# A change to a kernel

A Trainium2 kernel in raw Bass. Each change is traced through the code before it is run; then its result is given, and at the end why.

## The inputs

From the reference program:

~~~python
kernel_name = 'mk_decoder_preln_d2_seqx_r8_2d64e8'
~~~

The reference program's inputs, by name, type and shape:

~~~text
x: float32 [32, 64, 128]
ctx_512: float32 [32, 64, 64]
itok_BxS2xS_0_7: int32 [32, 64, 64]
L0_attn_wq: float32 [128, 128]
L0_attn_bq: float32 [128]
L0_attn_wk: float32 [128, 128]
L0_attn_bk: float32 [128]
L0_attn_wv: float32 [128, 128]
L0_attn_bv: float32 [128]
L0_attn_wo: float32 [128, 128]
L0_attn_bo: float32 [128]
L0_xattn_Wq: float32 [128, 1024]
L0_xattn_Wk: float32 [64, 1024]
L0_xattn_Wv: float32 [64, 1024]
L0_xattn_Wo: float32 [1024, 128]
L0_xattn_bo: float32 [128]
L0_ffn_W1: float32 [128, 32]
L0_ffn_b1: float32 [32]
L0_ffn_W2: float32 [32, 8]
L0_ffn_b2: float32 [8]
L0_ffn_Wa: float32 [8, 128, 512]
L0_ffn_Wb: float32 [8, 512, 128]
L1_attn_Wq: float32 [128, 128]
L1_attn_Wk: float32 [128, 128]
L1_attn_Wv: float32 [128, 128]
L1_attn_Wo: float32 [128, 128]
L1_attn_norm_w: float32 [16]
L1_xattn_proj_in: float32 [8, 256, 128]
L1_xattn_proj_out: float32 [8, 128, 256]
L1_ffn_Wr: float32 [128, 16]
L1_ffn_br: float32 [16]
L1_ffn_W1: float32 [16, 128, 512]
L1_ffn_W3: float32 [16, 128, 512]
L1_ffn_W2: float32 [16, 512, 128]
L1_ffn_gamma: float32 [16, 128]
L1_ffn_beta: float32 [16, 128]
~~~

## The kernel

This version passes the check below. Parts that the changes do not touch are left out, as marked.

~~~python
from contextlib import ExitStack
import numpy as np
import concourse.bass as bass
from concourse import mybir
from concourse.alu_op_type import AluOpType as ALU
ACT = mybir.ActivationFunctionType
AX = mybir.AxisListType
F32 = mybir.dt.float32
I32 = mybir.dt.int32
U32 = mybir.dt.uint32
F32R = mybir.dt.float32r
B, S, D = 32, 64, 128
P = 128
T = B * S // P
EPS = 1e-5
# ... lines 16 to 20 left out
H1, D1 = 8, 16
EX, FX = 8, 256
E1, F1, K1 = 16, 512, 2
SLOTS = (K1 * B * S + E1 * (P - 1)) // P
CAP = T * P
SPARE_ROW = E1 * CAP
IDLE = K1 * B * S
CONST_WIDTHS = [P, P + H0, H1, P, P, E1, SLOTS, E1, K1 * T, 1]
G = 4
GROUPS = T // G
WHOLE = -(-((GROUPS - 1) * G * P * K1 - E1 * (P - 1)) // P)
PIECE = 2
PIECES = T // PIECE
# ... lines 34 to 43 stand in the diff
    def on(self, instruction):
        instruction.then_inc(self.sem, self.unit)
        self.n += self.unit
        return self.n
# ... lines 48 to 57 left out
def build(nc, a, out):
# ... lines 59 to 61 left out
    ctx = ExitStack()
    with ctx:
        def sem(name):
            return ctx.enter_context(nc.semaphore(name))
        def sb(name, shape, dt=F32, at=None):
            return (at or ctx).enter_context(nc.sbuf_tensor(name, shape, dt))
        def twice(name, shape, dt=F32, at=None):
            return [sb(f"{name}{u}", shape, dt, at) for u in range(2)]
# ... lines 70 to 76 stand in the diff
        consts = sb("consts", [P, a["consts"].shape[1]])
        cut = iter(np.cumsum([0] + CONST_WIDTHS).tolist())
        ident, same_head0, head_of1, causal, before, ids, slot_start, first_rows, places_of, idle_place = (
            consts[:, c:c + w] for c, w in zip(cut, CONST_WIDTHS))
        neghalf = sb("neghalf", [P, H1])
        hT = twice("hT", [P, P])
        o_tok, oT = twice("o_tok", [P, D]), twice("oT", [P, P])
        norm_sets = [tuple(twice(f"{name}_{k}_", [P, w]) for name, w in (("h", D), ("stat", 6), ("mv", 2), ("ve", 1), ("rstd", 1)))
# ... lines 85 to 87 left out
        narrow_mem = sb("narrow_mem", [P, 2 * E0 * F0])
        wza = narrow_mem[:, 0:E0 * F0].rearrange("p (e f) -> p e f", e=E0)
        wzb = narrow_mem[:, E0 * F0:].rearrange("p (e c d) -> p e c d", e=E0, d=D)
# ... lines 91 to 97 stand in the diff
        ghid = twice("ghid", [P, C0, G * P])
        wz = ExitStack()
        wza_high, wza_low = sb("wza_high", [P, E0 * F0], at=wz), sb("wza_low", [P, E0 * F0], at=wz)
        w1 = ExitStack()
        wq0, wkv0, wo0 = sb("wq0", [P, D], at=w1), sb("wkv0", [P, 2 * D], at=w1), sb("wo0", [P, D], at=w1)
        bq0, bkv0, bo0 = sb("bq0", [P, 1], at=w1), sb("bkv0", [P, 2 * D], at=w1), sb("bo0", [P, D], at=w1)
        wqk, wvo, box = sb("wqk", [P, JX, P], at=w1), sb("wvo", [P, JX, D], at=w1), sb("box", [P, D], at=w1)
        q_exps, q_pos, qf, k_exps, k_pos, kf = (twice(n, [P, P], at=w1) for n in ("q_exps", "q_pos", "qf", "k_exps", "k_pos", "kf"))
        kvb, kvsum = twice("kvb", [P, 2 * D + H0], at=w1), twice("kvsum", [P, 2, D + H0], at=w1)
        den = twice("den", [P, H0], at=w1)
        w1a = ExitStack()
        wqT, wkT, wvT = (sb(n, [P, JX, P], at=w1a) for n in ("wqT", "wkT", "wvT"))
        wox = sb("wox", [P, JX, D], at=w1a)
        w1a.close()
        w2 = ExitStack()
        qx, prT, ov = (twice(n, [P, JX, P], at=w2) for n in ("qx", "prT", "ov"))
        pr = twice("pr", [P, HX, S], at=w2)
        ctxT, ctxd = twice("ctxT", [P, 2, P], at=w2), twice("ctxd", [P, 2, P], at=w2)
        top, tot = twice("top", [P, HX], at=w2), twice("tot", [P, HX], at=w2)
# ... lines 117 to 119 left out
        rh, zl, one = sb("rh", [R0, B], at=w3), sb("zl", [B, E0], at=w3), sb("one", [B, 1], at=w3)
        best, share0 = sb("best", [B, 8], at=w3), sb("share0", [B, K0, S], at=w3)
        best_at, best_atf, zone_start = sb("best_at", [B, 8], U32, at=w3), sb("best_atf", [B, 8], at=w3), sb("zone_start", [B, 8], at=w3)
        hots0, both0 = sb("hots0", [B, K0, E0], at=w3), sb("both0", [B, E0], at=w3)
        size0_i = sb("size0_i", [B, E0], I32, at=w3)
        size0, end0, ones0 = sb("size0", [B, E0], at=w3), sb("end0", [B, E0], at=w3), sb("ones0", [B, B], at=w3)
        half_at, halves, row_start = sb("half_at", [B, K0], at=w3), sb("halves", [B, 7, E1], at=w3), sb("row_start", [B, 1], at=w3)
        in_half = sb("in_half", [B, K0, 7 * E1], at=w3)
        zslot_row, zslot_zone = sb("zslot_row", [1, ZHALVES], U32, at=w3), sb("zslot_zone", [1, ZSLOTS], U32, at=w3)
        zslot_w = sb("zslot_w", [P, ZSLOTS], at=w3)
        zx = twice("zx", [P, 2, P], at=w3)
        zhid, zhidT = twice("zhid", [P, F0], at=w3), twice("zhidT", [P, C0, P], at=w3)
        zy, YT = twice("zy", [P, D], at=w3), sb("YT", [P, B * S], at=w3)
# ... lines 133 to 135 left out
        wpi_high, wpi_low = sb("wpi_high", [P, EX, FX]), sb("wpi_low", [P, EX, FX])
        rows = twice("rows", [P, G, K1, D + 1])
# ... lines 138 to 149 left out
        hT4 = chosen[:].rearrange("p t s -> p (t s)")[:, 0:G * P].bitcast(F32).rearrange("p (t n) -> p t n", t=G)
        size, end, gap, size_i = sb("size", [1, E1]), sb("end", [1, E1]), sb("gap", [1, E1]), sb("size_i", [1, E1], I32)
        slot_ef = sb("slot_ef", [1, SLOTS])
# ... lines 153 to 162 stand in the diff
        places, answer_at = sb("places", [P, SLOTS], at=w6), twice("answer_at", [P, 1], U32, at=w6)
        aside, gb = twice("aside", [P, 1], at=w6), twice("gb", [P, 2 * D], at=w6)
        w6.close()
        silu = [t[:, 0, :] for t in ghid]
        prodT = [t[:, 1, :].rearrange("p (c n) -> p c n", n=P) for t in ghid]
# ... lines 168 to 170 left out
        a_ld, t_ld = Tally(sem("causal_weights_loaded"), 16), Tally(sem("router1_loaded"), 16)
        zones_ld, ens_ld = Tally(sem("zone_weights_loaded"), 16), Tally(sem("ensemble_weights_loaded"), 16)
# ... lines 173 to 175 left out
        filled = Tally(sem("filled"))
# ... lines 177 to 195 left out
        z_back, z_streamed = sem("z_back"), sem("z_streamed")
        gate_step = sem("gate_step")
        n1 = Norm(stream_norms, 2 * T, norm_sets[0], bank[0][:, 0:P], lambda n: norm_sets[0][0][n % 2][:], lambda n: hT[n % 2][:])
# ... lines 199 to 207 stand in the diff
        r_rooted, r_turned, r_moved = sem("r_rooted"), sem("r_turned"), sem("r_moved")
        r_step = Tally(sem("route_step"))
        rows_in, affine_in = [sem(f"rows_in{u}") for u in range(2)], [sem(f"affine_in{u}") for u in range(2)]
# ... lines 211 to 217 left out
        def run(step, n, count=T):
            if 0 <= n < count:
                step(n)
# ... lines 221 to 225 left out
        def norm_moments(z, n):
# ... lines 227 to 229 left out
            DVE.bn_stats(z.stat[n % 2][:], X[:, n, :]).then_inc(z.moments, 1)
        def norm_gather(z, n):
            DVE.wait_ge(z.moments, 3 * (z.base + n) + 1)
            if n > 1:
                DVE.wait_ge(z.normed, z.base + n - 1)
            DVE.bn_aggr(z.mv[n % 2][:], z.stat[n % 2][:]).then_inc(z.moments, 1)
        def norm_invert(z, n):
            DVE.wait_ge(z.moments, 3 * (z.base + n) + 2)
            if n > 1:
                DVE.wait_ge(z.root, z.base + n - 1)
            DVE.tensor_scalar(z.ve[n % 2][:], z.mv[n % 2][:, 1:2], EPS, None, ALU.add).then_inc(z.moments, 1)
        def norm_root(z, n):
            POOL.wait_ge(z.moments, 3 * (z.base + n + 1))
            if n > 1:
                POOL.wait_ge(z.normed, z.base + n - 1)
            POOL.tensor_tensor(z.rstd[n % 2][:], z.ve[n % 2][:], neghalf[:, 0:1], ALU.pow).then_inc(z.root, 1)
        def norm_apply(z, n):
# ... lines 247 to 250 left out
            DVE.tensor_scalar(z.h_of(n), X[:, n, :], z.mv[n % 2][:, 0:1], z.rstd[n % 2][:, 0:1],
                              ALU.subtract, ALU.mult).then_inc(z.normed, 1)
        def norm_turn(z, n):
            PE.wait_ge(z.normed, z.base + n + 1)
            if n > 0:
                PE.wait_ge(z.moved, z.base + n)
            PE.transpose(z.turn, z.h_of(n), ident).then_inc(z.turned, 1)
        def norm_move(z, n):
# ... lines 259 to 265 stand in the diff
            first_ld.on(SP.dma_start(wq0[:], a["L0_attn_wq"]))
            first_ld.on(SP.dma_start(wkv0[:, 0:D], a["L0_attn_wk"]))
# ... lines 268 to 273 left out
            first_ld.on(ACTE.dma_start(bo0[:], row(a["L0_attn_bo"])))
        def pool_first():
# ... lines 276 to 281 stand in the diff
            cx_ld.on(SP.dma_start(wqT[:], a["L0_xattn_WqT"].rearrange("(j p) n -> p j n", p=P)))
            cx_ld.on(SP.dma_start(wox[:], a["L0_xattn_Wo"].rearrange("(j p) n -> p j n", p=P)))
            cx_ld.on(SP.dma_start(box[:], row(a["L0_xattn_bo"])))
            SP.wait_ge(filled.sem, zeroed)
# ... lines 286 to 291 left out
            r_ld.on(SP.dma_start(rb1[:], a["L0_ffn_b1"].rearrange("(n o) -> n o", o=1)))
            r_ld.on(SP.dma_start(rb2[:], row(a["L0_ffn_b2"], B)))
# ... lines 294 to 300 stand in the diff
            t_ld.on(SP.dma_start(br[:], row(a["L1_ffn_br"])))
            g_ld.on(SP.dma_start(chosen[:], a["itok_tokens"].rearrange("(t p) k -> p t k", p=P)))
# ... lines 303 to 305 left out
            ens_ld.on(SP.dma_start(wpi[:], a["proj_inT"]))
            ens_ld.on(SP.dma_start(wpo[:].rearrange("p e c i -> p (e c) i"), a["proj_outT"].rearrange("e (c p) i -> p (e c) i", p=P)))
# ... lines 308 to 315 left out
        def lin_sums(n):
# ... lines 317 to 321 left out
            for b in range(2):
                rows_b = slice(b * S, b * S + S)
                PE.matmul((bank[3], bank[7])[b][:, 0:D + H0], kf[u][rows_b, :], kvb[u][rows_b, D:], start=True, stop=True).then_inc(sums_made, 1)
        def lin_apply(n):
# ... lines 326 to 330 left out
            PE.matmul(bank[4][0:S, 0:D + H0], qf[u][:, 0:S], kvsum[u][:, 0, :], start=True, stop=True)
            PE.matmul(bank[4][S:P, 0:D + H0], qf[u][:, S:P], kvsum[u][:, 1, :], start=True, stop=True).then_inc(applied, 1)
        def lin_turn(n):
# ... lines 334 to 336 left out
            PE.transpose(bank[5][:, 0:P], o_tok[n % 2][:], ident).then_inc(o_turned0, 1)
        def lin_out(n):
# ... lines 339 to 341 left out
            PE.matmul(bank[6][:, 0:P], oT[n % 2][:], wo0[:], start=True, stop=True).then_inc(projected0, 1)
        def tensor_linear():
            PE.wait_ge(filled.sem, filled.n)
# ... lines 345 to 372 left out
        def lin_mask(n):
# ... lines 374 to 377 left out
            for b in range(2):
                DVE.tensor_tensor(kvsum[u][:, b, :], (bank[3], bank[7])[b][:, 0:D + H0], same_head0, ALU.mult).then_inc(sums_masked, 1)
# ... lines 380 to 385 left out
        def lin_invert(n):
            DVE.wait_ge(divided0, 3 * n + 1)
            DVE.reciprocal(den[n % 2][:], den[n % 2][:]).then_inc(divided0, 1)
        def lin_divide(n):
            u = n % 2
            DVE.wait_ge(divided0, 3 * n + 2)
            DVE.tensor_tensor(o_tok[u][:].rearrange("p (h e) -> p h e", h=H0), bank[4][:, 0:D].rearrange("p (h e) -> p h e", h=H0),
                              den[u][:].unsqueeze(2).to_broadcast([P, H0, DH0]), ALU.mult).then_inc(divided0, 1)
        def lin_stream(n):
            DVE.wait_ge(projected0, n + 1)
            DVE.wait_ge(n0_added, n + 1)
            DVE.tensor_tensor(X[:, n, :], X[:, n, :], bank[6][:, 0:P], ALU.add).then_inc(streamed0, 1)
# ... lines 398 to 401 left out
        def vector_linear():
            DVE.wait_ge(filled.sem, filled.n)
# ... lines 404 to 421 left out
        def lin_turn_move(n):
# ... lines 423 to 425 left out
            ACTE.activation(oT[n % 2][:], bank[5][:, 0:P], ACT.Copy).then_inc(o_moved0, 1)
# ... lines 427 to 436 left out
        def scalar_linear():
            ACTE.wait_ge(filled.sem, filled.n)
# ... lines 439 to 445 left out
        def lin_add(n):
            POOL.wait_ge(n0.normed, n0.base + n + 1)
            POOL.tensor_tensor(X[:, n, :], X[:, n, :], bo0[:], ALU.add).then_inc(n0_added, 1)
        def pool_linear():
            POOL.wait_ge(filled.sem, filled.n)
# ... lines 451 to 469 left out
        def scalar_fold():
            ends(ACTE, 1)
            ACTE.wait_ge(folded, JX)
            for k in range(2):
                ACTE.activation(wvo[:, 4 * k:4 * k + 4, :], bank[2 + k][:].rearrange("p (j n) -> p j n", j=4), ACT.Copy).then_inc(fold_moved_a, 1)
# ... lines 475 to 507 left out
        def cross_mix(n):
# ... lines 509 to 511 left out
            for b in range(2):
                PE.matmul(bank[4 + b][:], ctxd[u][:, b, :], prT[u][:, :, b * S:(b + 1) * S], start=True, stop=True).then_inc(mixed, 1)
# ... lines 514 to 520 left out
        def cross_norm_turn(n):
            if n >= ZONE_LAG:
                PE.wait_ge(nz_lowered, n - ZONE_LAG + 1)
                PE.wait_ge(nz_pooled, n - ZONE_LAG + 1)
            norm_turn(nx, n)
        def zone_norm_turn(n):
            PE.wait_ge(nx.moved, nx.base + min(n + ZONE_LAG, T))
# ... lines 528 to 542 left out
        def cross_shift(n):
            u = n % 2
            for k in range(2):
# ... lines 546 to 550 left out
                DVE.tensor_reduce(top[u][:, heads], s, AX.X, ALU.max).then_inc(shifted, 1)
# ... lines 552 to 554 left out
        def cross_share(n):
            u = n % 2
            for k in range(2):
# ... lines 558 to 561 left out
                DVE.tensor_reduce(tot[u][:, heads], pr[u][:, heads, :], AX.X, ALU.add).then_inc(summed, 1)
                DVE.wait_ge(summed, 4 * n + 2 * k + 1)
                DVE.reciprocal(tot[u][:, heads], tot[u][:, heads]).then_inc(summed, 1)
        def cross_stream(n):
            DVE.wait_ge(projectedx, n + 1)
            DVE.wait_ge(nx_added, n + 1)
            DVE.tensor_tensor(X[:, n, :], X[:, n, :], bank[7][:, 0:D], ALU.add).then_inc(streamedx, 1)
# ... lines 569 to 579 left out
        def zone_lower(n):
            DVE.wait_ge(nz.moved, nz.base + n + 1)
            DVE.tensor_tensor(HT_low[:, n, :].bitcast(F32R), nz.turn, HT[:, n, :], ALU.subtract).then_inc(nz_lowered, 1)
            DVE.tensor_reduce(pooled[:, 2 * n:2 * n + 2], nz.turn.rearrange("p (b n) -> p b n", b=2), AX.X, ALU.add).then_inc(nz_pooled, 1)
        def zone_round(n):
            part = slice(n * ZONE_PART, (n + 1) * ZONE_PART)
            DVE.tensor_copy(wza_high[:, part].bitcast(F32R), narrow_mem[:, part]).then_inc(wza_rounded, 1)
# ... lines 587 to 608 left out
        def cross_raise(n):
            for k in range(2):
                heads = slice(8 * k, 8 * k + 8)
                ACTE.wait_ge(shifted, 4 * n + 2 * k + 2)
                ACTE.activation(pr[n % 2][:, heads, :], pr[n % 2][:, heads, :], ACT.Exp, scale=DX ** -0.5).then_inc(raised, 1)
        def cross_turn_move(n):
            for k in range(2):
# ... lines 616 to 618 left out
                ACTE.activation(prT[n % 2][:, 4 * k:4 * k + 4, :], bank[4 + k][:].rearrange("p (j n) -> p j n", j=4),
                                ACT.Copy).then_inc(p_moved, 1)
        def cross_mix_move(n):
            for b in range(2):
# ... lines 623 to 625 left out
                ACTE.activation(ov[n % 2][:, :, b * S:(b + 1) * S], bank[4 + b][:].rearrange("p (j n) -> p j n", j=JX),
                                ACT.Copy).then_inc(mix_moved, 1)
        def cross_query_move(n):
            for k in range(2):
# ... lines 630 to 632 left out
                ACTE.activation(qx[n % 2][:, 4 * k:4 * k + 4, :], bank[k][:].rearrange("p (j n) -> p j n", j=4),
                                ACT.Copy).then_inc(q_moved, 1)
# ... lines 635 to 644 left out
        def cross_add(n):
            POOL.wait_ge(nx.normed, nx.base + n + 1)
            POOL.tensor_tensor(X[:, n, :], X[:, n, :], box[:], ALU.add).then_inc(nx_added, 1)
        def zone_add(n):
            POOL.wait_ge(nz.normed, nz.base + n + 1)
            POOL.tensor_tensor(X[:, n, :], X[:, n, :], norm_sets[1][0][n % 2][:], ALU.add).then_inc(nz_added, 1)
        def cross_weigh(n):
            u = n % 2
            for k in range(2):
                heads = slice(8 * k, 8 * k + 8)
                POOL.wait_ge(summed, 4 * n + 2 * k + 2)
                POOL.tensor_tensor(pr[u][:, heads, :], pr[u][:, heads, :],
                                   tot[u][:, heads].unsqueeze(2).to_broadcast([P, 8, S]), ALU.mult).then_inc(shared, 1)
        def zone_remainder(n):
            part = slice(n * ZONE_PART, (n + 1) * ZONE_PART)
            POOL.wait_ge(wza_rounded, n + 1)
            POOL.tensor_tensor(wza_low[:, part].bitcast(F32R), narrow_mem[:, part], wza_high[:, part], ALU.subtract).then_inc(wza_lowered, 1)
# ... lines 662 to 689 left out
        def sync_cross():
            ends(SP, 2)
            SP.wait_ge(filled.sem, filled.n)
# ... lines 693 to 724 left out
        def zone_y_turn(n):
# ... lines 726 to 728 left out
            PE.transpose(bank[6 + n % 2][:, 0:P], zy[n % 2][:], ident).then_inc(z_y_turned, 1)
# ... lines 730 to 772 left out
        def zone_move(n):
# ... lines 774 to 776 left out
            ACTE.activation(zhidT[n % 2][:], bank[2 + n % 2][:].rearrange("p (c n) -> p c n", c=C0), ACT.Copy).then_inc(z_moved, 1)
        def zone_weigh(n):
# ... lines 779 to 781 left out
            ACTE.activation(zy[n % 2][:], bank[4 + n % 2][:, 0:D], ACT.Copy, scale=zslot_w[:, n:n + 1]).then_inc(z_weighed, 1)
        def scalar_zones():
# ... lines 784 to 786 left out
            ACTE.activation(rh[:], bank[6][0:R0, 0:B], ACT.Tanh, bias=rb1[:, 0:1], scale=1.0 / S).then_inc(z_tanh, 1)
# ... lines 788 to 797 left out
        def vector_zone_routes():
            z = z_step
            first3 = slice(0, K0)
            DVE.wait_ge(filled.sem, filled.n)
# ... lines 802 to 817 left out
            z.on(DVE.tensor_tensor(hots0[:], ids[0:B, 0:E0].unsqueeze(1).to_broadcast([B, K0, E0]),
                                   best_atf[:, first3].unsqueeze(2).to_broadcast([B, K0, E0]), ALU.is_equal))
            DVE.wait_ge(z.sem, z.n)
            z.on(DVE.tensor_reduce(both0[:], hots0[:].rearrange("b k e -> b e k"), AX.X, ALU.add))
# ... lines 822 to 824 left out
            z.on(DVE.tensor_scalar(zone_start[:], best_atf[:], float(F0), float((E0 - 1) * F0), ALU.mult, ALU.min))
# ... lines 826 to 832 left out
            z.on(DVE.tensor_tensor_scan(end0[:], ones0[:, 0:E0], size0[:], 0.0, ALU.mult, ALU.add))
# ... lines 834 to 838 left out
            z.on(DVE.tensor_tensor(hots0[:], hots0[:], end0[:].unsqueeze(1).to_broadcast([B, K0, E0]), ALU.mult))
            DVE.wait_ge(z.sem, z.n)
            z.on(DVE.tensor_reduce(half_at[:], hots0[:], AX.X, ALU.add))
            DVE.wait_ge(z_raised, 1)
            z.on(DVE.tensor_reduce(one[:], best[:, first3], AX.X, ALU.add))
            DVE.wait_ge(z.sem, z.n)
            z.on(DVE.reciprocal(one[:], one[:]))
            DVE.wait_ge(z.sem, z.n)
            z.on(DVE.tensor_tensor(in_half[:], halves[:].rearrange("b q r -> b (q r)").unsqueeze(1).to_broadcast([B, K0, 7 * E1]),
                                   half_at[:].unsqueeze(2).to_broadcast([B, K0, 7 * E1]), ALU.is_equal))
            z.on(DVE.tensor_scalar(share0[:], best[:, first3].unsqueeze(2).to_broadcast([B, K0, S]), one[:, 0:1], None, ALU.mult))
# ... lines 850 to 852 left out
            z.on(DVE.tensor_scalar(zslot_row[:], bank[4][0:1, 0:ZHALVES], float((B - 1) * S), None, ALU.min))
# ... lines 854 to 856 left out
        def zone_add_up(n, rows_at):
            DVE.wait_ge(z_y_turned, n + 1)
            for g in range(2):
                if n > 0 or g > 0:
                    DVE.wait_ge(z_added, 2 * n + g)
                there = bass.ds(rows_at[g], S)
                DVE.tensor_tensor(YT[:, there], YT[:, there], bank[6 + n % 2][:, g * S:(g + 1) * S], ALU.add).then_inc(z_added, 1)
        def gate_make(g, e, n):
            tiles = slice(g * G, (g + 1) * G)
            if n > 0:
                DVE.wait_ge(gate_step, 2 * n)
            DVE.scalar_tensor_tensor(out=picked[:], in0=chosen[:, tiles, :], scalar=float(e), in1=weight[:, tiles, :],
                                     op0=ALU.is_equal, op1=ALU.mult).then_inc(gate_step, 1)
            DVE.wait_ge(gate_step, 2 * n + 1)
            DVE.tensor_reduce(gate[:, tiles, e:e + 1], picked[:], AX.X, ALU.add).then_inc(gate_step, 1)
        def vector_zones():
# ... lines 873 to 875 left out
            DVE.wait_ge(filled.sem, filled.n)
            gates = [(g, e) for g in range(GROUPS) for e in range(E0)]
            for n in range(ZSLOTS + 3):
                if n >= 3:
                    rows_at = zone_numbers(DVE, mybir.EngineType.DVE, zslot_row, 2 * (n - 3), 2, (B - 1) * S)
# ... lines 881 to 884 left out
            for g in range(GROUPS):
                tiles = slice(g * G, (g + 1) * G)
                DVE.wait_ge(z_back, g + 1)
                DVE.tensor_tensor(X[:, tiles, :], X[:, tiles, :], bank[g][:].rearrange("p (t d) -> p t d", t=G), ALU.add).then_inc(z_streamed, 1)
            DVE.drain().then_inc(dve_end, 1)
        def zone_pick(n, rows_at):
            if n > 1:
                POOL.wait_ge(z_widened, n - 1)
            for g in range(2):
                POOL.tensor_copy(zx[n % 2][:, :, g * S:(g + 1) * S].bitcast(F32R),
                                 HT2[:, :, bass.ds(rows_at[g], S)].bitcast(F32R)).then_inc(z_picked, 1)
        def pool_zones():
# ... lines 897 to 902 stand in the diff
                rows_at = zone_numbers(POOL, mybir.EngineType.Pool, zslot_row, 2 * n, 2, (B - 1) * S)
                zone_pick(n, rows_at)
            POOL.drain().then_inc(pool_end, 1)
        def sync_zones():
            ends(SP, 3)
            SP.wait_ge(pad_made, 1)
            padded.on(SP.dma_start(a["routed_rows"].rearrange("(j p) d -> p j d", p=P),
                                   pad_row[:].unsqueeze(1).to_broadcast([P, SPARE_ROW // P + 1, D + 1])))
            ends(SP, 4)
# ... lines 912 to 918 stand in the diff
            if n > 0:
                PE.wait_ge(qkv_moved, 3 * n)
            PE.matmul(bank[1][:, 0:P], wqk1[:, 0, :], hT[u][:], start=True, stop=True)
            PE.matmul(bank[1][:, P:2 * P], wqk1[:, 1, :], hT[u][:], start=True, stop=True)
            PE.matmul(bank[1][:, 2 * P:3 * P], hT[u][:], wv1[:], start=True, stop=True).then_inc(qkv_made, 1)
        def causal_score(n):
            u = n % 2
# ... lines 926 to 951 stand in the diff
            norm_turn(n1, n)
        def ens_norm_turn(n):
            PE.wait_ge(n1.moved, n1.base + min(n + ENS_LAG, T))
            if n > 0:
                PE.wait_ge(ne_lowered, n)
            norm_turn(ne, n)
        def tensor_causal():
            ends(PE, 4)
# ... lines 960 to 1065 stand in the diff
            norm_move(n1, n)
        def causal_project_move(n):
            u = n % 2
# ... lines 1069 to 1113 stand in the diff
        counts = bank[6][:, G * E1:(2 * G + 1) * E1].rearrange("p (t e) -> p t e", t=G + 1)
        ranks, totals = counts[:, 0:G, :], counts[:, G, :]
        r_at = {}
        def flat(m):
            return m.rearrange("p t e -> p (t e)")
        def over_e(m):
            return m.unsqueeze(1).to_broadcast([P, G, E1])
        def ens_widen(g, e, n):
            for c in range(CX):
# ... lines 1123 to 1125 left out
                f, tiles = slice(c * P, (c + 1) * P), slice(g * G, (g + 1) * G)
                PE.matmul(up[:], wpi_high[:, e, f].bitcast(F32R), HT[:, tiles, :].bitcast(F32R), start=True, stop=False)
                PE.matmul(up[:], wpi_low[:, e, f].bitcast(F32R), HT[:, tiles, :].bitcast(F32R), start=False, stop=False)
                PE.matmul(up[:], wpi_high[:, e, f].bitcast(F32R), HT_low[:, tiles, :].bitcast(F32R), start=False, stop=True).then_inc(e_widened, 1)
        def ens_narrow(g, e, n):
# ... lines 1131 to 1134 left out
            for j in range(G):
                for c in range(CX):
                    m = PE.matmul(o[:, j * P:(j + 1) * P], ghid[e % 2][:, c, j * P:(j + 1) * P], wpo[:, e, c, :],
                                  start=(c == 0), stop=(c == CX - 1))
            m.then_inc(e_narrowed, 1)
        def route_turn(g):
            if g > 0:
                PE.wait_ge(r_moved, g)
            for t in range(G):
                PE.wait_ge(r_step.sem, r_at[g, "normed"] - G + 1 + t)
                m = PE.transpose(bank[7][:, t * P:(t + 1) * P], rows[g % 2][:, t, 0, 0:D], ident)
# ... lines 1146 to 1157 left out
        def tensor_ensemble():
            ends(PE, 5)
            PE.wait_ge(ens_ld.sem, ens_ld.n)
# ... lines 1161 to 1174 left out
        def ens_stream(g, e, n):
# ... lines 1176 to 1179 left out
            for j in range(G):
                t = g * G + j
                DVE.scalar_tensor_tensor(out=X[:, t, :], in0=o[:, j * P:(j + 1) * P], scalar=gate[:, t, e:e + 1], in1=X[:, t, :],
                                         op0=ALU.mult, op1=ALU.add).then_inc(e_streamed, 1)
        def route_begin(g):
# ... lines 1185 to 1188 left out
            for t in range(G):
                z.on(DVE.bn_stats(stat4[:, t, :], X[:, g * G + t, :]))
# ... lines 1191 to 1318 left out
        def route_move(g):
# ... lines 1320 to 1322 left out
            ACTE.activation(hT4, bank[7][:].rearrange("p (t n) -> p t n", t=G), ACT.Copy).then_inc(r_moved, 1)
        def route_copy(g):
# ... lines 1325 to 1327 left out
            ACTE.activation(rows[g % 2][:, :, 1, 0:D], rows[g % 2][:, :, 0, 0:D], ACT.Copy).then_inc(r_copied, 1)
        def scalar_ensemble():
            ends(ACTE, 5)
            ACTE.preload_act_table(ACT.Silu)
            for g in range(GROUPS):
                for e in range(EX):
                    n = g * EX + e
                    for c in range(CX):
# ... lines 1336 to 1338 left out
                        ACTE.activation(ghid[n % 2][:, c, :], bank[(n * CX + c) % 4][:], ACT.Relu).then_inc(e_raised, 1)
# ... lines 1340 to 1343 left out
        def route_root(g):
# ... lines 1345 to 1347 left out
            POOL.tensor_tensor(rstd4[:], ve4[:], neghalf[:, 0:G], ALU.pow).then_inc(r_rooted, 1)
# ... lines 1349 to 1370 left out
        def slot_turn(n):
# ... lines 1372 to 1377 left out
            PE.transpose(bank[2 * u][:, 0:P], xg[u][:, 0:D], ident).then_inc(x_turned, 1)
# ... lines 1379 to 1420 left out
        def slot_x_move(n):
# ... lines 1422 to 1424 left out
            ACTE.activation(hT[n % 2][:], bank[2 * (n % 2)][:, 0:P], ACT.Copy).then_inc(x_moved, 1)
# ... lines 1426 to 1432 left out
        def slot_hidden_move(n):
# ... lines 1434 to 1436 left out
            ACTE.activation(prodT[n % 2], bank[4][:].rearrange("p (c n) -> p c n", c=C1), ACT.Copy).then_inc(h_moved, 1)
# ... lines 1438 to 1446 left out
        def slot_note(n):
# ... lines 1448 to 1451 left out
            DVE.scalar_tensor_tensor(out=aside[u][:], in0=xg[u][:, D:], scalar=float(IDLE), in1=slot_start[:, n:n + 1],
                                     op0=ALU.is_ge, op1=ALU.mult).then_inc(noted, 1)
            DVE.wait_ge(noted, 2 * n + 1)
            DVE.tensor_tensor(places[:, n:n + 1], aside[u][:], xg[u][:, D:], ALU.add).then_inc(noted, 1)
        def slot_product(n):
            DVE.wait_ge(gated, n + 1)
            DVE.wait_ge(value_up, n + 1)
            DVE.tensor_tensor(silu[n % 2], silu[n % 2], bank[2 * (n % 2) + 1][:], ALU.mult).then_inc(product, 1)
        _, stat, mv, ve, rstd = norm_sets[1]
        def slot_moments(n):
# ... lines 1462 to 1470 left out
            DVE.tensor_scalar(ve[u][:], mv[u][:, 1:2], EPS, None, ALU.add).then_inc(y_moments, 1)
# ... lines 1472 to 1474 left out
            DVE.scalar_tensor_tensor(out=yn[u][:], in0=y, scalar=mv[u][:, 0:1], in1=gb[u][:, 0:D],
                                     op0=ALU.subtract, op1=ALU.mult).then_inc(y_centred, 1)
        def slot_finish(n):
# ... lines 1478 to 1480 left out
            DVE.scalar_tensor_tensor(out=yn[u][:], in0=yn[u][:], scalar=rstd[u][:, 0:1], in1=gb[u][:, D:2 * D],
                                     op0=ALU.mult, op1=ALU.add).then_inc(y_done, 1)
# ... lines 1483 to 1497 left out
        def slot_root(n):
# ... lines 1499 to 1502 left out
            POOL.tensor_tensor(rstd[u][:], ve[u][:], neghalf[:, 0:1], ALU.pow).then_inc(y_root, 1)
# ... lines 1504 to 1535 left out
        def slot_affine(n):
# ... lines 1537 to 1540 left out
            SP.dma_start(gb[u][:], a["gamma_beta"][bass.ds(e, 1), :].to_broadcast([P, 2 * D])).then_inc(affine_in[u], 16)
# ... lines 1542 to 1574 left out
        def vector_answers():
# ... lines 1576 to 1584 left out
            for i in range(PIECES):
                DVE.wait_ge(arrived[i].sem, 16)
                for k in range(K1):
                    for t in range(i * PIECE, (i + 1) * PIECE):
                        if k:
                            DVE.wait_ge(added, done - PIECE + 1)
                        DVE.scalar_tensor_tensor(out=X[:, t, :], in0=got[:, t, k, :], scalar=shares[:, k, t:t + 1], in1=X[:, t, :],
                                                 op0=ALU.mult, op1=ALU.add).then_inc(added, 1)
# ... lines 1593 to 1639 left out
~~~

## The check

Each version is built for the chip and then run in the instruction-level simulator with its race detector on. The run must end, and the outputs must be finite and agree with the reference within bounds. A version can fail by a data race, a semaphore race, a deadlock, NaN or inf, wrong values, a read of memory that it has not written, or a refusal by the build. The simulator fills memory that was never written with NaN and refuses most reads of bytes that still belong to an earlier tile.

## Change 1, to the kernel above

~~~diff
--- before.py
+++ after.py
@@ -34,10 +34,8 @@
 ZSLOTS = (K0 * B + E0) // 2
 ZHALVES = 2 * ZSLOTS
 C0, CX, C1 = F0 // P, FX // P, F1 // P
-ZONE_LAG, ENS_LAG = 5, 9
+ZONE_LAG, ENS_LAG = 5, 8
 ZONE_PART, ENS_PART = E0 * F0 // T, EX * FX // T
-W17 = H1 * (D1 + 1)
-PER_BANK = 3
 class Tally:
     def __init__(self, sem, unit=1):
         self.sem, self.unit, self.n = sem, unit, 0
@@ -70,7 +68,8 @@
         def row(src, parts=P):
             return src.rearrange("(o n) -> o n", o=1).to_broadcast([parts, src.shape[0]])
         PE, DVE, ACTE, POOL, SP = nc.tensor, nc.vector, nc.scalar, nc.gpsimd, nc.sync
-        bank = [ctx.enter_context(nc.psum_tensor(f"bank{k}", [P, 512], F32)) for k in range(8)]
+        banks = ctx.enter_context(nc.psum_tensor("banks", [P, 8, 512], F32))
+        bank = [banks[:, k, :] for k in range(8)]
         X = sb("X", [P, T, D])
         HT2 = sb("HT2", [P, 2, T * P])
         HT, HT_low = (HT2[:, k, :].rearrange("p (t n) -> p t n", t=T) for k in range(2))
@@ -91,7 +90,7 @@
         w2e = narrow_mem[:].rearrange("p (e d) -> p e d", d=D)
         wpi, wpo = sb("wpi", [P, EX, FX]), sb("wpo", [P, EX, CX, D])
         rw1, rw2, rb1, rb2 = sb("rw1", [P, R0]), sb("rw2", [R0, E0]), sb("rb1", [R0, 1]), sb("rb2", [B, E0])
-        wqk1, wv1, wo1, nw1 = sb("wqk1", [P, 2, D]), sb("wv1", [P, D]), sb("wo1", [P, D]), sb("nw1", [P, 1])
+        wqk1, wv1, wo1, nw1 = sb("wqk1", [P, 2, D]), sb("wv1", [P, D]), sb("wo1", [P, 2, D]), sb("nw1", [P, 1])
         wr, br = sb("wr", [P, E1]), sb("br", [P, E1])
         chosen, weight = sb("chosen", [P, T, S], I32), sb("weight", [P, T, CD])
         picked, gate = sb("picked", [P, G, S]), sb("gate", [P, T, EX])
@@ -153,10 +152,13 @@
         slot_e, slot_g, slot_row = (sb(n, [1, SLOTS], U32) for n in ("slot_e", "slot_g", "slot_row"))
         w4 = ExitStack()
         kT, qT = twice("kT", [P, P], at=w4), twice("qT", [P, P], at=w4)
-        by_head = [t[:].rearrange("p c n -> p (c n)").rearrange("p (k h n) -> p k h n", k=2, h=H1) for t in ghid]
-        qh, sm = [t[:, 0] for t in by_head], [t[:, 1] for t in by_head]
-        v1, o17 = twice("v1_", [P, H1, D1 + 1], at=w4), twice("o17_", [P, H1, D1 + 1], at=w4)
-        dn, sq, on = twice("dn", [P, H1], at=w4), twice("sq", [P, H1, D1], at=w4), twice("on", [P, H1, D1], at=w4)
+        v1 = [sb(f"v1_{u}", [P, H1, 2 * D1], at=w4) for u in range(3)]
+        in_hid = [t[:].rearrange("p c n -> p (c n)") for t in ghid]
+        q4, sm = [t[:, 0:4 * P].rearrange("p (s i) -> p s i", s=4) for t in in_hid], [t[:, 4 * P:8 * P].rearrange("p (h i) -> p h i", h=H1) for t in in_hid]
+        sq1, rt1 = ([t[:, k * P:(k + 2) * P].rearrange("p (b n) -> p b n", b=2) for t in in_hid] for k in (8, 10))
+        on1 = [t[:, 12 * P:14 * P].rearrange("p (r b i) -> p r b i", r=2, b=2) for t in in_hid]
+        pair_mean, causal_half = oT[0][:], o_tok[0][:, 0:S]
+        quarter_of, pairs_of, is_sum = (o_tok[0][:, S + 4 * k:S + 4 * k + 4] for k in range(3))
         w4.close()
         w6 = ExitStack()
         xg, yn = twice("xg", [P, D + 1], at=w6), twice("yn", [P, D], at=w6)
@@ -199,9 +201,10 @@
         ne = Norm(store_norms, T, norm_sets[1], bank[0][:, P:2 * P], lambda n: norm_sets[1][0][n % 2][:], lambda n: HT[:, n, :], rounds=True)
         ne_lowered = sem("ne_lowered")
         wo1_scaled = sem("wo1_scaled")
-        qkv_made, qkv_moved, spread, scored1, masked = (sem(n) for n in ("qkv_made", "qkv_moved", "spread", "scored1", "masked"))
-        mixed1, taken, divided1, rooted1, normed1 = (sem(n) for n in ("mixed1", "taken", "divided1", "rooted1", "normed1"))
-        o_turned1, o_moved1, projected1, streamed1 = (sem(n) for n in ("o_turned1", "o_moved1", "projected1", "streamed1"))
+        causal_made, qkv_made, qkv_moved, spread, scored1, masked = (sem(n) for n in (
+            "causal_made", "qkv_made", "qkv_moved", "spread", "scored1", "masked"))
+        mixed1, squared1, floored1, summed1, rooted1 = (sem(n) for n in ("mixed1", "squared1", "floored1", "summed1", "rooted1"))
+        inverted1, divided1, projected1, streamed1 = (sem(n) for n in ("inverted1", "divided1", "projected1", "streamed1"))
         wpi_rounded, wpi_lowered = sem("wpi_rounded"), sem("wpi_lowered")
         e_widened, e_raised, e_narrowed, e_streamed = (sem(n) for n in ("e_widened", "e_raised", "e_narrowed", "e_streamed"))
         rows_sent, r_scored, r_raised, r_ranked, r_copied = (sem(n) for n in ("rows_sent", "r_scored", "r_raised", "r_ranked", "r_copied"))
@@ -259,7 +262,7 @@
             ACTE.wait_ge(z.turned, z.base + n + 1)
             dst = z.hT_of(n)
             ACTE.activation(dst.bitcast(F32R) if z.rounds else dst, z.turn, ACT.Copy).then_inc(z.moved, 1)
-        zeroed = 3
+        zeroed = 4
         def sync_first():
             first_ld.on(SP.dma_start(X[:], a["x"].rearrange("b s d -> (b s) d").rearrange("(t p) d -> p t d", p=P)))
             first_ld.on(SP.dma_start(consts[:], a["consts"]))
@@ -276,6 +279,7 @@
             filled.on(POOL.memset(neghalf[:], -0.5))
             filled.on(POOL.memset(wkT[:], 0.0))
             filled.on(POOL.memset(wvT[:], 0.0))
+            filled.on(POOL.memset(wo1[:], 0.0))
             for u in range(2):
                 filled.on(POOL.memset(kvb[u][:, 2 * D:], 1.0))
         def sync_weights():
@@ -294,7 +298,9 @@
             a_ld.on(SP.dma_start(wqk1[:, 0, :], a["L1_attn_WqT"]))
             a_ld.on(SP.dma_start(wqk1[:, 1, :], a["L1_attn_WkT"]))
             a_ld.on(SP.dma_start(wv1[:], a["L1_attn_WvT"]))
-            a_ld.on(SP.dma_start(wo1[:], a["L1_attn_WoT"]))
+            for h in range(H1):
+                q, r = h // 2, h % 2
+                a_ld.on(SP.dma_start(wo1[32 * q:32 * q + D1, r, :], a["L1_attn_WoT"][h * D1:(h + 1) * D1, :]))
             for k in range(H1):
                 a_ld.on(SP.dma_start(nw1[k * D1:(k + 1) * D1, :], a["L1_attn_norm_w"].rearrange("(n o) -> n o", o=1)))
             t_ld.on(SP.dma_start(wr[:], a["L1_ffn_Wr"]))
@@ -897,6 +903,7 @@
             ends(POOL, 3)
             filled.on(POOL.memset(pad_row[:], 0.0))
             filled.on(POOL.memset(YT[:], 0.0))
+            pool_causal_tables()
         def pool_zone_slots():
             POOL.wait_ge(z_step.sem, z_at["listed"])
             for n in range(ZSLOTS):
@@ -912,7 +919,11 @@
             narrow_ld.on(SP.dma_start(w2e, a["L1_ffn_W2"].rearrange("e (c p) d -> p (e c) d", p=P)))
             for k, name in enumerate(("L1_ffn_W1", "L1_ffn_W3")):
                 experts_ld.on(SP.dma_start(w13[:, k, :].rearrange("d (e f) -> d e f", e=E1), a[name].rearrange("e d f -> d e f")))
-        head_place = [(bank[4 + hd // PER_BANK], hd % PER_BANK) for hd in range(H1)]
+        scores1 = banks[:, 2:4, 0:4 * S]
+        mixes1 = banks[:, 4:6, 0:2 * S]
+        roots1, out1 = bank[6][:, 0:4 * S], bank[7][:, 0:D]
+        def chunk(b):
+            return slice(b * S, (b + 1) * S)
         def causal_project(n):
             u = n % 2
             PE.wait_ge(n1.moved, n1.base + n + 1)
@@ -926,26 +937,35 @@
             PE.wait_ge(spread, n + 1)
             PE.wait_ge(qkv_moved, 3 * n + 3)
             if n > 0:
-                PE.wait_ge(masked, 2 * n)
-            for k in range(2):
-                PE.matmul(bank[2 + k][:], kT[u][:], qh[u][:, 4 * k:4 * k + 4, :].rearrange("p h n -> p (h n)"),
-                          start=True, stop=True).then_inc(scored1, 1)
+                PE.wait_ge(masked, n)
+            for g in range(2):
+                for b in range(2):
+                    m = PE.matmul(scores1[chunk(b), g, :], kT[u][chunk(g), chunk(b)], q4[u][chunk(g), :, chunk(b)], start=True, stop=True)
+            m.then_inc(scored1, 1)
         def causal_mix(n):
-            u = n % 2
-            PE.wait_ge(masked, 2 * n + 2)
-            if n > 0:
-                PE.wait_ge(taken, H1 * n)
-            for hd, (bk, k) in enumerate(head_place):
-                m = PE.matmul(bk[:, k * W17:(k + 1) * W17], sm[u][:, hd, :], v1[u][:].rearrange("p h d -> p (h d)"), start=True, stop=True)
+            PE.wait_ge(masked, n + 1)
+            PE.wait_ge(qkv_moved, 3 * n + 3)
+            if n > 0:
+                PE.wait_ge(divided1, n)
+            for r in range(2):
+                for q in range(4):
+                    for b in range(2):
+                        h = 2 * q + r
+                        m = PE.matmul(mixes1[32 * q:32 * q + 32, b, chunk(r)], v1[n % 3][chunk(b), h, :], sm[n % 2][chunk(b), h, :],
+                                      start=True, stop=True)
             m.then_inc(mixed1, 1)
-        def causal_turn(n):
-            PE.wait_ge(normed1, n + 1)
+        def causal_sum(n):
+            PE.wait_ge(floored1, n + 1)
+            if n > 0:
+                PE.wait_ge(rooted1, n)
+            PE.matmul(roots1, pair_mean, sq1[n % 2].rearrange("p b n -> p (b n)"), start=True, stop=True).then_inc(summed1, 1)
+        def causal_out(n):
+            PE.wait_ge(divided1, n + 1)
             if n > 0:
                 PE.wait_ge(streamed1, n)
-            PE.transpose(bank[7][:, 0:P], on[n % 2][:].rearrange("p h d -> p (h d)"), ident).then_inc(o_turned1, 1)
-        def causal_out(n):
-            PE.wait_ge(o_moved1, n + 1)
-            PE.matmul(bank[7][:, P:2 * P], oT[n % 2][:], wo1[:], start=True, stop=True).then_inc(projected1, 1)
+            for r in range(2):
+                m = PE.matmul(out1, on1[n % 2][:, r].rearrange("p b i -> p (b i)"), wo1[:, r, :], start=(r == 0), stop=(r == 1))
+            m.then_inc(projected1, 1)
         def causal_norm_turn(n):
             if n >= ENS_LAG:
                 PE.wait_ge(ne_lowered, n - ENS_LAG + 1)
@@ -960,106 +980,65 @@
             PE.wait_ge(a_ld.sem, a_ld.n)
             PE.wait_ge(filled.sem, filled.n)
             PE.wait_ge(wo1_scaled, 1)
+            PE.wait_ge(causal_made, 7)
             for m in range(T + ENS_LAG):
+                run(causal_sum, m - 5)
+                run(causal_out, m - 6)
+                run(causal_score, m - 3)
+                run(causal_project, m - 2)
+                run(ens_norm_turn, m - ENS_LAG)
+                run(causal_norm_turn, m - 1)
                 run(causal_mix, m - 4)
-                run(causal_turn, m - 7)
-                run(causal_norm_turn, m - 1)
-                run(ens_norm_turn, m - ENS_LAG)
-                run(causal_score, m - 3)
-                run(causal_out, m - 7)
-                run(causal_project, m - 2)
             PE.drain().then_inc(pe_end, 1)
-        def causal_mask(n, k):
-            DVE.wait_ge(scored1, 2 * n + k + 1)
+        def causal_mask(n):
+            DVE.wait_ge(scored1, n + 1)
             if n > 1:
                 DVE.wait_ge(mixed1, n - 1)
-            DVE.tensor_tensor(sm[n % 2][:, 4 * k:4 * k + 4, :], bank[2 + k][:].rearrange("p (h n) -> p h n", h=4),
-                              causal.unsqueeze(1).to_broadcast([P, 4, P]), ALU.mult).then_inc(masked, 1)
-        def causal_take(n):
-            DVE.wait_ge(mixed1, n + 1)
-            if n > 1:
-                DVE.wait_ge(divided1, 7 * (n - 1))
-            for hd, (bk, k) in enumerate(head_place):
-                c = k * W17 + hd * (D1 + 1)
-                DVE.tensor_copy(o17[n % 2][:, hd, :], bk[:, c:c + D1 + 1]).then_inc(taken, 1)
-        def causal_divide(n, k):
-            u = n % 2
-            row_sum = o17[u][:, :, D1]
-            if k == 0:
-                DVE.wait_ge(taken, H1 * (n + 1))
-                if n > 1:
-                    DVE.wait_ge(normed1, n - 1)
-                m = DVE.scalar_tensor_tensor(out=dn[u][:], in0=row_sum, scalar=-1.0, in1=row_sum, op0=ALU.mult, op1=ALU.max)
-            else:
-                DVE.wait_ge(divided1, 7 * n + k)
-            if k == 1:
-                m = DVE.tensor_scalar(dn[u][:], dn[u][:], 1.0, None, ALU.max)
-            if k == 2:
-                m = DVE.reciprocal(dn[u][:], dn[u][:])
-            if k == 3:
-                if n > 1:
-                    DVE.wait_ge(o_turned1, n - 1)
-                m = DVE.tensor_tensor(on[u][:], o17[u][:, :, 0:D1], dn[u][:].unsqueeze(2).to_broadcast([P, H1, D1]), ALU.mult)
-            if k == 4:
-                m = DVE.tensor_tensor(sq[u][:], on[u][:], on[u][:], ALU.mult)
-            if k == 5:
-                m = DVE.tensor_reduce(dn[u][:], sq[u][:], AX.X, ALU.add)
-            if k == 6:
-                m = DVE.tensor_scalar(dn[u][:], dn[u][:], 1.0 / D1, EPS, ALU.mult, ALU.add)
-            m.then_inc(divided1, 1)
-        def causal_scale(n):
-            u = n % 2
+            DVE.tensor_tensor(sm[n % 2].rearrange("p (g s) i -> p g s i", g=2), scores1.rearrange("p g (s i) -> p g s i", s=4),
+                              causal_half.unsqueeze(1).unsqueeze(1).to_broadcast([P, 2, 4, S]), ALU.mult).then_inc(masked, 1)
+        def causal_floor(n):
+            DVE.wait_ge(squared1, n + 1)
+            DVE.tensor_scalar(sq1[n % 2], sq1[n % 2], is_sum[:, 0:1], None, ALU.max).then_inc(floored1, 1)
+        def causal_invert(n):
             DVE.wait_ge(rooted1, n + 1)
-            DVE.tensor_tensor(on[u][:], on[u][:], dn[u][:].unsqueeze(2).to_broadcast([P, H1, D1]), ALU.mult).then_inc(normed1, 1)
+            DVE.reciprocal(rt1[n % 2], rt1[n % 2]).then_inc(inverted1, 1)
+        def causal_divide(n):
+            DVE.wait_ge(inverted1, n + 1)
+            if n > 1:
+                DVE.wait_ge(projected1, n - 1)
+            DVE.tensor_tensor(on1[n % 2].rearrange("p r b i -> p b r i"), mixes1.rearrange("p b (r i) -> p b r i", r=2),
+                              rt1[n % 2].rearrange("p b (r i) -> p b r i", r=2), ALU.mult).then_inc(divided1, 1)
         def causal_stream(n):
             DVE.wait_ge(projected1, n + 1)
-            DVE.tensor_tensor(X[:, n, :], X[:, n, :], bank[7][:, P:2 * P], ALU.add).then_inc(streamed1, 1)
+            DVE.tensor_tensor(X[:, n, :], X[:, n, :], out1, ALU.add).then_inc(streamed1, 1)
         def ens_norm_moments(n):
             DVE.wait_ge(streamed1, n + 1)
             norm_moments(ne, n)
         def ens_lower(n):
             DVE.wait_ge(ne.moved, ne.base + n + 1)
             DVE.tensor_tensor(HT_low[:, n, :].bitcast(F32R), ne.turn, HT[:, n, :], ALU.subtract).then_inc(ne_lowered, 1)
-        wpi_f, wpi_hf, wpi_lf = (w[:].rearrange("p e f -> p (e f)") for w in (wpi, wpi_high, wpi_low))
-        def ens_round(n):
-            part = slice(n * ENS_PART, (n + 1) * ENS_PART)
-            DVE.tensor_copy(wpi_hf[:, part].bitcast(F32R), wpi_f[:, part]).then_inc(wpi_rounded, 1)
         def vector_causal():
             ends(DVE, 4)
             DVE.wait_ge(a_ld.sem, a_ld.n)
             DVE.tensor_scalar(wo1[:], wo1[:], nw1[:, 0:1], None, ALU.mult).then_inc(wo1_scaled, 1)
             DVE.wait_ge(filled.sem, filled.n)
-            DVE.wait_ge(wo1_scaled, 1)
-            DVE.wait_ge(ens_ld.sem, ens_ld.n)
+            DVE.wait_ge(causal_made, 7)
             for m in range(T + ENS_LAG):
-                run(causal_scale, m - 7)
                 run(lambda n: norm_apply(n1, n), m - 1)
                 run(lambda n: norm_apply(ne, n), m - ENS_LAG)
                 run(lambda n: norm_moments(n1, n), m)
-                run(ens_norm_moments, m - 8)
-                run(lambda n: causal_divide(n, 0), m - 5)
+                run(ens_norm_moments, m - 7)
                 run(lambda n: norm_gather(n1, n), m)
-                run(lambda n: norm_gather(ne, n), m - 8)
-                run(lambda n: causal_divide(n, 1), m - 5)
+                run(causal_invert, m - 5)
                 run(lambda n: norm_invert(n1, n), m)
-                run(lambda n: causal_divide(n, 2), m - 5)
-                run(lambda n: norm_invert(ne, n), m - 8)
-                run(lambda n: causal_divide(n, 3), m - 5)
-                run(causal_take, m - 4)
-                run(lambda n: causal_divide(n, 4), m - 5)
-                run(lambda n: causal_mask(n, 0), m - 3)
-                run(lambda n: causal_divide(n, 5), m - 5)
-                run(lambda n: causal_mask(n, 1), m - 3)
-                run(lambda n: causal_divide(n, 6), m - 5)
-                run(causal_stream, m - 7)
-                run(ens_round, m)
+                run(causal_divide, m - 5)
+                run(lambda n: norm_gather(ne, n), m - 7)
+                run(lambda n: norm_invert(ne, n), m - 7)
+                run(causal_stream, m - 6)
+                run(causal_mask, m - 3)
                 run(ens_lower, m - ENS_LAG)
+                run(causal_floor, m - 4)
             DVE.drain().then_inc(dve_end, 1)
-        def causal_turn_move(n):
-            ACTE.wait_ge(o_turned1, n + 1)
-            if n > 1:
-                ACTE.wait_ge(projected1, n - 1)
-            ACTE.activation(oT[n % 2][:], bank[7][:, 0:P], ACT.Copy).then_inc(o_moved1, 1)
         def causal_norm_move(n):
             if n > 1:
                 ACTE.wait_ge(qkv_made, n - 1)
@@ -1069,45 +1048,73 @@
             ACTE.wait_ge(qkv_made, n + 1)
             if n > 1:
                 ACTE.wait_ge(spread, n - 1)
-                ACTE.wait_ge(scored1, 2 * n - 2)
-                ACTE.wait_ge(mixed1, n - 1)
+                ACTE.wait_ge(scored1, n - 1)
             ACTE.activation(qT[u][:], bank[1][:, 0:P], ACT.Copy).then_inc(qkv_moved, 1)
             ACTE.activation(kT[u][:], bank[1][:, P:2 * P], ACT.Copy).then_inc(qkv_moved, 1)
-            ACTE.activation(v1[u][:, :, 0:D1], bank[1][:, 2 * P:3 * P].rearrange("p (h d) -> p h d", h=H1), ACT.Copy).then_inc(qkv_moved, 1)
+            if n > 2:
+                ACTE.wait_ge(mixed1, n - 2)
+            ACTE.activation(v1[n % 3][:, :, 0:D1], bank[1][:, 2 * P:3 * P].rearrange("p (h d) -> p h d", h=H1), ACT.Copy).then_inc(qkv_moved, 1)
+        def causal_square(n):
+            ACTE.wait_ge(mixed1, n + 1)
+            if n > 1:
+                ACTE.wait_ge(summed1, n - 1)
+            ACTE.activation(sq1[n % 2], mixes1, ACT.Square).then_inc(squared1, 1)
+        def causal_root(n):
+            ACTE.wait_ge(summed1, n + 1)
+            if n > 1:
+                ACTE.wait_ge(divided1, n - 1)
+            ACTE.activation(rt1[n % 2].rearrange("p b n -> p (b n)"), roots1, ACT.Sqrt, scale=EPS).then_inc(rooted1, 1)
+        wpi_f, wpi_hf, wpi_lf = (w[:].rearrange("p e f -> p (e f)") for w in (wpi, wpi_high, wpi_low))
+        def ens_round(n):
+            part = slice(n * ENS_PART, (n + 1) * ENS_PART)
+            ACTE.activation(wpi_hf[:, part].bitcast(F32R), wpi_f[:, part], ACT.Copy).then_inc(wpi_rounded, 1)
         def scalar_causal():
             ends(ACTE, 4)
+            ACTE.preload_act_table(ACT.Sqrt)
+            ACTE.wait_ge(ens_ld.sem, ens_ld.n)
             ACTE.wait_ge(a_ld.sem, a_ld.n)
             ACTE.wait_ge(filled.sem, filled.n)
             for m in range(T + ENS_LAG):
-                run(causal_turn_move, m - 7)
+                run(causal_root, m - 5)
+                run(causal_project_move, m - 2)
+                run(lambda n: norm_move(ne, n), m - ENS_LAG)
                 run(causal_norm_move, m - 1)
-                run(lambda n: norm_move(ne, n), m - ENS_LAG)
-                run(causal_project_move, m - 2)
+                run(ens_round, m)
+                run(causal_square, m - 4)
             ACTE.drain().then_inc(act_end, 1)
         def causal_spread(n):
             u = n % 2
             POOL.wait_ge(qkv_moved, 3 * n + 1)
             if n > 1:
-                POOL.wait_ge(scored1, 2 * n - 2)
-            POOL.tensor_tensor(qh[u], qT[u][:].unsqueeze(1).to_broadcast([P, H1, P]),
-                               head_of1.unsqueeze(2).to_broadcast([P, H1, P]), ALU.mult).then_inc(spread, 1)
-        def causal_root(n):
-            POOL.wait_ge(divided1, 7 * (n + 1))
-            POOL.tensor_tensor(dn[n % 2][:], dn[n % 2][:], neghalf[:, 0:H1], ALU.pow).then_inc(rooted1, 1)
+                POOL.wait_ge(scored1, n - 1)
+            POOL.tensor_tensor(q4[u], qT[u][:].unsqueeze(1).to_broadcast([P, 4, P]),
+                               quarter_of.unsqueeze(2).to_broadcast([P, 4, P]), ALU.mult).then_inc(spread, 1)
         def ens_remainder(n):
             part = slice(n * ENS_PART, (n + 1) * ENS_PART)
             POOL.wait_ge(wpi_rounded, n + 1)
             POOL.tensor_tensor(wpi_lf[:, part].bitcast(F32R), wpi_f[:, part], wpi_hf[:, part], ALU.subtract).then_inc(wpi_lowered, 1)
+        def pool_causal_tables():
+            h = head_of1.rearrange("p (q r) -> p r q", r=2)
+            POOL.tensor_tensor(causal_half, causal[:, 0:S], causal[:, S:P], ALU.add).then_inc(causal_made, 1)
+            POOL.tensor_tensor(quarter_of, head_of1[:, 0:4], head_of1[:, 4:8], ALU.add).then_inc(causal_made, 1)
+            POOL.tensor_tensor(pairs_of, h[:, 0, :], h[:, 1, :], ALU.add).then_inc(causal_made, 1)
+            POOL.tensor_tensor(is_sum[:, 1:3], h[:, 1, 0:2], h[:, 1, 2:4], ALU.add).then_inc(causal_made, 1)
+            POOL.wait_ge(causal_made, 4)
+            POOL.tensor_tensor(is_sum[:, 0:1], is_sum[:, 1:2], is_sum[:, 2:3], ALU.add).then_inc(causal_made, 1)
+            POOL.wait_ge(causal_made, 5)
+            POOL.tensor_scalar(is_sum[:, 3:4], is_sum[:, 0:1], 1.0 / D1 - 1.0 / D1 / EPS, 1.0 / D1 / EPS, ALU.mult, ALU.add).then_inc(causal_made, 1)
+            POOL.wait_ge(causal_made, 6)
+            POOL.tensor_tensor(pair_mean.rearrange("p (q k) -> p q k", q=4), pairs_of.unsqueeze(2).to_broadcast([P, 4, 32]),
+                               is_sum[:, 3:4].unsqueeze(1).to_broadcast([P, 4, 32]), ALU.mult).then_inc(causal_made, 1)
         def pool_causal():
             ends(POOL, 4)
-            for u in range(2):
-                filled.on(POOL.memset(v1[u][:], 1.0))
+            for v in v1:
+                filled.on(POOL.memset(v[:], 1.0))
             POOL.wait_ge(ens_ld.sem, ens_ld.n)
             for m in range(T + ENS_LAG):
                 run(lambda n: norm_root(n1, n), m)
-                run(lambda n: norm_root(ne, n), m - 8)
                 run(causal_spread, m - 2)
-                run(causal_root, m - 5)
+                run(lambda n: norm_root(ne, n), m - 7)
                 run(ens_remainder, m)
             POOL.drain().then_inc(pool_end, 1)
         logits = bank[6][:, 0:G * E1].rearrange("p (t e) -> p t e", t=G)
~~~

### Trace

1. Hunks in order.
 - ENS_LAG goes from 9 to 8; W17 and PER_BANK go.
 - Eight PSUM tensors become one `banks` [P, 8, 512], with `bank[k]` as views.
 - wo1 becomes [P, 2, D].
 - w4 gets three v1 buffers [P, 8, 32]; q4, sm, sq1, rt1 and on1 are cut from ghid; tables sit in oT[0] and o_tok[0].
 - Semaphores taken, normed1, o_turned1 and o_moved1 go; causal_made, squared1, floored1, summed1 and inverted1 are new.
 - `zeroed` goes to 4, with a wo1 memset; eight wo1 DMAs.
 - pool_causal_tables is called in pool_zones.
 - score, mix, sum and out are new on PE, and the PE loop is reordered.
 - The DVE, ACT and POOL loops are rewritten; ens_round moves to ACT, and the ne norm moves to m - 7.

2. Sizes. T = 32*64/128 = 16. The old by_head view needs 2*8*128 = 2048 floats per partition in ghid. The new cuts are q4 0:512, sm 512:1024, sq1 1024:1280, rt1 1280:1536 and on1 1536:1792. They are disjoint and fit. In o_tok[0], causal_half is 0:64, quarter_of 64:68, pairs_of 68:72 and is_sum 72:76, inside 128.

3. Is wo1's zero fill ordered with its DMAs? Pool memsets neghalf, wkT, wvT, wo1: the fourth increment. SP executes `SP.wait_ge(filled.sem, zeroed)` with 4 before the DMAs. DVE scales only after `DVE.wait_ge(a_ld.sem, a_ld.n)`. Row 32q+d holds head 2q+r, and nw1 at that row is norm_w[d], since 32q is a multiple of 16. Ordered and correctly indexed.

4. Are the tables written before use? Four increments come before wait 4, then 5, 6 and 7, with waits at each dependent step, as the Trainium skill's GPSIMD page asks where one Pool instruction needs another's output. PE and DVE wait for 7. POOL's own causal_spread reads quarter_of, whose completion was covered by its waits. The is_sum column 0 is head 1+5+3+7, that is the odd 16-row groups, where v1 holds ones. The weight there is 6250 - 6249.9375 = 0.0625, and 6250 elsewhere. This assumes head_of1 holds plain ones; its maker is not printed.

5. Does the algebra hold? Rows of squares give mean(mix²)/EPS, and the sixteen sum rows give max(sum², 1). `ACT.Sqrt, scale=EPS` yields sqrt(mean + EPS*den²), and mix over that equals the former normalised value. It matches.

6. PSUM tiling. Scores: row tile g writes bank 2+g, and column tile b writes partitions 64b on. Mixes: row tile b writes bank 4+b, with q at partitions 32q. The Trainium skill's PSUM page warns of two row tiles in one bank × quadrant; here row tiles always differ in bank. Each mix matmul is a single group on its own columns, so a later start flag clearing bits harms nothing. The output groups on bank 7 run start then stop consecutively.

7. Reuse of buffers at a middle trip, n = 5. Score waits masked 5, mix waits divided1 5, sum waits rooted1 5, out waits streamed1 5. Square waits summed1 4 before rewriting sq1[1]; root waits divided1 4; divide waits projected1 4; v1[2] waits mixed1 3, so mix 2 is done. All are covered.

8. Now bank 0, which n1 (columns 0:128) and ne (128:256) share. The unchanged guard is `PE.wait_ge(n1.moved, n1.base + min(n + ENS_LAG, T))` in ens_norm_turn. The PE loop now issues, within one m, `run(ens_norm_turn, m - ENS_LAG)` and then `run(causal_norm_turn, m - 1)`. The old loop had them the other way round. Does the wait still have its increments ahead of it?
 - Old numbers, m = 9: causal_norm_turn(8) first, so tiles 0..8 are turned and nine moves can arrive. ens_norm_turn(0) waited for 9. Met.
 - New numbers: m = 1 to 7 issue causal_norm_turn(0) to (6), seven tiles. At m = 8, ens_norm_turn(0) waits for n1.base + min(8, 16) = n1.base + 8. causal_norm_turn(7) comes after it on the same PE queue.

9. Can the eighth increment come from elsewhere? `n1.moved` is raised in norm_move, which begins with `ACTE.wait_ge(z.turned, z.base + n + 1)`. For n = 7 that needs n1.base + 8 turns, and the eighth is the transpose behind the blocked wait. n1.base is 2*T = 32, after two norms of 16 tiles; ne is built on store_norms. So the count stands at base + 7. PE waits on ACT for tile 7, and ACT waits on PE for tile 7's transpose.

10. Does an earlier wait stop the loops before m = 8? PE trips 5 to 7 run sum 0..2 and out 0..1. sum(0) needs floored1 1: DVE issues floor(0) at m = 4, after ACT's square(0) at the end of its m = 4, after PE's mix(0) at m = 4. divide(0) follows invert(0) and root(0) in m = 5. mix(1) at the end of PE m = 5 waits divided1 1, which DVE reaches from sum(0), issued first in m = 5. The pipeline moves until m = 8.

11. Other engines at that point. DVE applies n1 tile 7 at m = 8, and ens_norm_moments(0) at m = 7 needs streamed1 1, from out(0) at PE m = 6, so ne tile 0 can be normalised. ens_norm_turn(0) therefore has its data and lacks only the moved count. No other semaphore releases PE.

12. Weighing. The algebra, tables, tiling and slot waits close. The SBUF total cannot be formed from the printed lines, and the scaling of head_of1 is not printed. The reordered PE pair is certain on every schedule: at m = 8 PE waits for base + 8 when only base + 7 can exist. The forecast is a deadlock in the causal phase.

Verdict before the run: it deadlocks (chance of passing: 3 in 100).

### Result

The version deadlocked.

~~~text
DeadlockException: Deadlock detected!
simulate(): machine quiescent with 9 timeline(s) still parked — deadlock:
  Core 0: ACT waits for PE, PE waits for ACT.
  Core 0: ACT is stuck at I-11027 (Activation, kernel.py:264): store_norm_turned (Sem128) is 16 and must be >= 17. PE I-9745 (Matmult, kernel.py:260) would add 1, but comes 1 instruction after I-9744, where PE is stuck; 15 more instructions would add to it.
  Core 0: PE is stuck at I-9744 (EventSemaphore, just before kernel.py:260): stream_norm_moved (Sem124) is 39 and must be >= 40. ACT I-11030 (Activation, kernel.py:264) would add 1, but comes 2 instructions after I-11027, where ACT is stuck; 8 more instructions would add to it.
  Core 0: PL is stuck at I-9437 (TensorTensor, kernel.py:1095): wpi_rounded (Sem204) is 8 and must be >= 9. ACT I-11031 (Activation, kernel.py:1070) would add 1, but comes 3 instructions after I-11027, where ACT is stuck; 7 more instructions would add to it.
  Core 0: SP is stuck at I-17070 (TensorLoad, kernel.py:1370): route_step (Sem218) is 0 and must be >= 132. DVE I-11234 (Memset, kernel.py:1307) would add 1, but comes 272 instructions after I-10463, where DVE is stuck; 193 more instructions would add to it.
  Core 0: DVE is stuck at I-10463 (TensorTensor, kernel.py:1019): store_norm_moved (Sem129) is 16 and must 
~~~

## Trying a fix

Steps 8 and 9 found it: PE's stream_norm_moved is 39, needs 40 (32 + 8). ACT's store_norm_turned 16, needing 17, shows the reversed pair there too: `norm_move(ne, n)` precedes `causal_norm_move`. Both pairs need n1 first, matching the unchanged guards. DVE's line is cut.

~~~diff
--- before.py
+++ after.py
@@ -987,6 +987,6 @@
                 run(causal_score, m - 3)
                 run(causal_project, m - 2)
+                run(causal_norm_turn, m - 1)
                 run(ens_norm_turn, m - ENS_LAG)
-                run(causal_norm_turn, m - 1)
                 run(causal_mix, m - 4)
             PE.drain().then_inc(pe_end, 1)
@@ -1078,6 +1078,6 @@
                 run(causal_root, m - 5)
                 run(causal_project_move, m - 2)
+                run(causal_norm_move, m - 1)
                 run(lambda n: norm_move(ne, n), m - ENS_LAG)
-                run(causal_norm_move, m - 1)
                 run(ens_round, m)
                 run(causal_square, m - 4)
~~~

At m = 8 PE turns n1 tile 7, ACT moves it, and the count 40 frees `ens_norm_turn(0)`. Later `causal_norm_turn` calls need only `ne_lowered` from the previous trip, so bank 0 stays exclusive. No count or space changes. The remaining risk is a fault hidden behind the deadlock: the unprinted scaling of `head_of1`, the unprinted waits, or the later phases that reuse the buffers. The printed waits close, so a pass is likely. Chance of passing: 84 in 100.

The patched version passed the check.

The run confirms that the two swaps end the deadlock; neither hunk was tested alone, and the patched version was not run on a chip. The patch cures the fault and gives up the change's order of both pairs. The forecast's "need only `ne_lowered`" is false: `norm_turn` also waits for `z.normed` and `z.moved`. Nor do the pairs "need n1 first": by the printed waits, the change's order could stay if `ens_norm_turn` waited for `min(n + ENS_LAG - 1, T)` and `cross`-phase code were left alone, with `causal_norm_turn` waiting from tile 7 on for `ne_lowered` one higher, `n - ENS_LAG + 2` (not run).

## Why change 1 failed

The deciding rule comes from the code: an increment never comes if it stands behind the wait that needs it, either in the same queue or in another queue behind a wait whose own increment the first wait holds back. Before the change, n1's call preceded ne's on both PE and ACT. A chip would hang too (not run): each engine's own instruction stream carries these semaphore waits, as a separate instruction on PE and on the waiting instruction on ACT.

The trace in hindsight. The trace's forecast of a deadlock was right, and step 8 decided it.

Step 9 is false in one part: "ACT waits on PE for tile 7's transpose". ACT never reaches that wait. It is parked one call earlier, in `norm_move(ne, n)` for tile 0. The trace thus missed that ACT's order closes a cycle of its own, which reordering PE alone would not lift (not run).

The deadlock does not settle the algebra, tables or PSUM tiling of steps 4 to 6; the patched version, which keeps those lines, settles them for the simulator only. Step 4 rested on the unprinted contents of `head_of1`. It also overstates the GPSIMD page, which asks for such a wait where a Pool instruction reads partitions that a different core wrote; in `pool_causal_tables` every operand starts at partition 0, so each core reads only what it wrote itself.

To carry over. When a software-pipelined loop's calls are reordered and one stage's wait counts another's progress through the lag, compute at the first trip where both run which increments stand ahead of that wait, on each engine in the chain.
